# A change to a kernel

A Trainium2 kernel in raw Bass. Each change is traced through the code before it is run; then its result is given, and at the end why.

## The inputs

From the reference program:

~~~python
kernel_name = 'mk_decoder_postln_d1_seqx_r8_0cf0f8'
~~~

The reference program's inputs, by name, type and shape:

~~~text
x: float32 [4, 256, 256]
ctx_2048: float32 [4, 256, 256]
mask_Bx1xS2_ff0: float32 [4, 1, 256]
L0_attn_Wqkv: float32 [768, 256]
L0_attn_b_qkv: float32 [768]
L0_attn_Wout: float32 [256, 256]
L0_attn_b_out: float32 [256]
L0_ffn_w_fc: float32 [640, 256]
L0_ffn_w_proj: float32 [256, 640]
~~~

## The kernel

This version passes the check below. Parts that the changes do not touch are left out, as marked.

~~~python
from contextlib import ExitStack
import numpy as np
import concourse.bass as bass
from concourse import mybir
F32 = mybir.dt.float32
BF16 = mybir.dt.bfloat16
FP16 = mybir.dt.float16
I32 = mybir.dt.int32
ALU = mybir.AluOpType
ACT = mybir.ActivationFunctionType
AX = mybir.AxisListType
P = 128
B, S, D, H = 4, 256, 256, 16
HD = D // H
T = B * S
TB = T // P
DC = D // P
F = 640
FC = F // P
HALF = T // 2
HC = P // HD
# ... lines 22 to 24 left out
ROW_BIAS = HD * len(PRODUCTS)
ROW_MAX = ROW_BIAS + 3
ROWS = ROW_MAX + 3
TRI = P + 2 * P
MASKED = -1.0e9
LN_EPS = 1e-5
FP8_MAX = 448.0
FP8_EPS = 1e-12
EXPONENT = 0x7F800000
FP8_SMALLEST = 2.0 ** -6
H_SCALE = 0.25
BANK_SM, BANK_ST, BANK_O, BANK_Y = 0, 4, 6, 7
# ... lines 37 to 44 stand in the diff
                   alibi, out):
    es = ExitStack()
    with es:
        def sb(name, shape, dt=F32):
            return es.enter_context(nc.sbuf_tensor(name, shape, dt))
        def sem(name):
            return es.enter_context(nc.semaphore(name))
        xT = sb("xT", [P, DC, T])
        x_res = sb("x_res", [P, TB, D])
        wqk = sb("wqk", [P, DC, 4, P])
        bqk = sb("bqk", [P, 4])
        wv = sb("wv", [P, DC, D])
        bv = sb("bv", [P, D])
        bo = sb("bo", [P, D])
        wo = sb("wo", [P, DC, D])
        wfc = sb("wfc", [P, DC, F])
        wpj = sb("wpj", [P, FC, D])
        wfc_t = sb("wfc_t", [P, DC, F], FP16)
        wpj_t = sb("wpj_t", [P, FC, D], FP16)
        w_low = sb("w_low", [P, FC * D], FP16)
        kv_ctx = sb("kv_ctx", [P, TB, D])
        kv_q = sb("kv_q", [P, TB, D], BF16)
        maskb = sb("maskb", [P, B, D])
        ones_b = sb("ones_b", [3, T], BF16)
        ident = sb("ident", [P, P], BF16)
        ident_f = sb("ident_f", [P, P])
        mask_qk = sb("mask_qk", [P, 2, P], BF16)
        mask_kq = sb("mask_kq", [P, 2, P], BF16)
        qk_t = sb("qk_t", [P, 2, HALF])
        qk_r = sb("qk_r", [P, 2, HALF])
        parts = sb("parts", [P, 3, 2, B, DC * S], BF16)
        stack_q = sb("stack_q", [P, B * H * S], BF16)
# ... lines 77 to 81 left out
        negm_p = sb("negm_p", [P, 2, 2, P // HC, HC], BF16)
        negm_T = sb("negm_T", [3 * HC, 2, S], BF16)
# ... lines 84 to 88 left out
        r1 = x_res
# ... lines 90 to 97 left out
        sc = sb("sc", [P, 32])
        qe = sb("qe", [P, 2, 2 * D])
# ... lines 100 to 106 left out
        h_hi = over(stack_k, 0, [P, FC, T], FP16)
        h_lo = over(stack_k, FC * T, [P, FC, T], FP16)
        x_qT = over(stack_k, 2 * FC * T, [P, DC, T], BF16)
        x2_hi = over(stack_k, (2 * FC + DC) * T, [P, DC, T], FP16)
        x2_lo = over(stack_k, (2 * FC + 2 * DC) * T, [P, DC, T], FP16)
        x2 = over(parts, 0, [P, TB, D], F32)
        x1m = over(parts, 2 * TB * D, [P, TB, D], F32)
        y_out = over(parts, 4 * TB * D, [P, TB, D], F32)
        x1 = over(stack_q, 0, [P, TB, D], F32)
        x_q = over(stack_q, 2 * TB * D, [P, TB, D], BF16)
        hu, hs = qk_t, qk_r
        magic = xT[:].rearrange("p c (a n) -> p (c a) n", n=D)
# ... lines 119 to 125 stand in the diff
        bq_done = sem("bq_done")
        qk_mm, qk_f32, qk_p0, qk_r1, qk_p1, qk_p2 = (sem(n) for n in (
            "qk_mm", "qk_f32", "qk_p0", "qk_r1", "qk_p1", "qk_p2"))
        stacked = [sem(f"stacked_{b}") for b in range(B)]
        stack_ready = sem("stack_ready")
        stack_const = sem("stack_const")
        v_mm, v_done, vb_done = sem("v_mm"), sem("v_done"), sem("vb_done")
        smax_mm, smax_red, mparts, mT_mm, mT_done, mrows = (sem(n) for n in (
            "smax_mm", "smax_red", "mparts", "mT_mm", "mT_done", "mrows"))
        st_mm, exp_done, pv_mm, o_copied = (sem(n) for n in (
            "st_mm", "exp_done", "pv_mm", "o_copied"))
        ot_mm, rden_done, o_done, oT_mm, oT_done, y_mm, r1_done = (sem(n) for n in (
            "ot_mm", "rden_done", "o_done", "oT_mm", "oT_done", "y_mm", "r1_done"))
        stat_done, aggr_done = sem("stat_done"), sem("aggr_done")
        ve_done, pow_done, rstd_done = sem("ve_done"), sem("pow_done"), sem("rstd_done")
        x1_done, x1m_done = sem("x1_done"), sem("x1m_done")
# ... lines 142 to 151 stand in the diff
        f1_mm, hu_done, hs_done, hhi_done, hlo_done, f2_mm, r3_done, y_done = (sem(n) for n in (
            "f1_mm", "hu_done", "hs_done", "hhi_done", "hlo_done", "f2_mm", "r3_done", "y_done"))
        stored = sem("stored")
        def wait(eng, s, value):
            if isinstance(value, int) and value <= 0:
# ... lines 157 to 165 left out
        def cols(b, i, first, count):
            at = (b * H + i) * S + first
            return slice(at, at + count) if isinstance(b, int) else bass.ds(at, count)
# ... lines 169 to 172 left out
        def diag(bank):
            return ps[:, bank, :].rearrange("p (a c) -> p a c", c=2 * P)[:, :, 0:P]
        units = [(half, j) for half in range(2) for j in range(4)]
        def unit_part(n, i):
            half, j = units[n]
            return parts[:, i, j // 2, 2 * half:2 * half + 2, (j % 2) * S:(j % 2 + 1) * S]
        def head(i):
            return HC * (i % 2) + i // 2
        blk_ctx = es.enter_context(nc.Block())
# ... lines 182 to 199 stand in the diff
                sp.wait_ge(stacked[b], 12 * 16)
                sp.nop().then_inc(stack_ready, 1)
            out_v = out.rearrange("b (c p) n -> p (b c) n", p=P)
            for n in range(B - 1):
                sp.wait_ge(y_done, 2 * n + 2)
                sp.dma_start(out_v[:, 2 * n:2 * n + 2, :], y_out[:, 2 * n:2 * n + 2, :]).then_inc(stored, 16)
            for k in range(TB - 2, TB):
                sp.wait_ge(y_done, k + 1)
                sp.dma_start(out_v[:, k:k + 1, :], y_out[:, k:k + 1, :]).then_inc(stored, 16)
            sp.wait_ge(stored, 16 * (B + 1))
        @blk_ctx.gpsimd
        def _(pool):
# ... lines 212 to 216 left out
            nc.gpsimd.memset(negm_p[:], 0.0).then_inc(zeros, 1)
# ... lines 218 to 220 left out
            nc.gpsimd.memset(mask_qk[:], 0.0)
            nc.gpsimd.memset(mask_kq[:], 0.0)
            step(nc.gpsimd.memset(ident_f[:], 0.0))
            nc.gpsimd.affine_select(out=mask_qk[:], in_=mask_qk[:], compare_op=ALU.is_ge, fill=MASKED,
# ... lines 225 to 229 left out
            nc.gpsimd.tensor_copy(ident[:], ident_f[:]).then_inc(consts, 1)
# ... lines 231 to 233 left out
            pool.dma_start(stack_k[ROW_BIAS:ROW_BIAS + 3, :].rearrange("p (b n) -> p b n", b=B),
                           alibi.unsqueeze(1).to_broadcast([3, B, H * S])).then_inc(stack_const, 16)
            def third_part(n):
                pool.wait_ge(qk_p1, n + 1)
                nc.gpsimd.tensor_tensor(out=unit_part(n, 2), in0=qk_r[:, n % 2, :].rearrange("p (b t) -> p b t", b=2),
                                        in1=unit_part(n, 1), op=ALU.subtract).then_inc(qk_p2, 1)
# ... lines 240 to 244 left out
            def rstds(n, of=(0, 1)):
                first, last = of[0], of[-1]
                wait_apart(pool, aggr_done, 2 * n + last + 1)
                later = isinstance(n, int) and n >= B
                side = n % 2 if later else 0
                if later and n >= B + 2 and first == 0:
                    u = n - 2 - B
                    pool.wait_ge(x2_done if u < B else y_done, 2 * (u % B) + 2)
                nc.gpsimd.tensor_scalar(ve[:, side, first:last + 1], mv[:, side, first:last + 1, 1], LN_EPS, None,
                                        ALU.add).then_inc(ve_done, 1)
                if later:
                    nc.gpsimd.tensor_scalar(nmean[:, side, first:last + 1], mv[:, side, first:last + 1, 0], -1.0,
                                            None, ALU.mult)
                before = n + (1 if len(of) == 1 and first == 1 else 0)
                pool.wait_ge(ve_done, before + 1)
                nc.gpsimd.tensor_tensor(out=rstd[:, side, first:last + 1], in0=ve[:, side, first:last + 1],
                                        in1=expo[:, first:last + 1], op=ALU.pow)\
                    .then_inc(pow_done if later else rstd_done, 1)
                if later:
                    pool.wait_ge(pow_done, before - B + 1)
                    nc.gpsimd.tensor_tensor(out=nbias[:, side, first:last + 1], in0=nmean[:, side, first:last + 1],
                                            in1=rstd[:, side, first:last + 1], op=ALU.mult).then_inc(rstd_done, 1)
            def add_mask(b):
                pool.wait_ge(x1_done, 2 * b + 2)
                nc.gpsimd.tensor_tensor(out=x1m[:, 2 * b:2 * b + 2, :], in0=x1[:, 2 * b:2 * b + 2, :],
# ... lines 270 to 273 left out
            pool.wait_ge(ld["x"], 16)
            pool.wait_ge(ld["bo"], 16)
            nc.gpsimd.tensor_tensor(out=x_res[:], in0=x_res[:],
                                    in1=bo[:].unsqueeze(1).to_broadcast([P, TB, D]),
                                    op=ALU.add).then_inc(xres_done, 1)
            pool.wait_ge(wsum, 2)
            step(nc.gpsimd.partition_all_reduce(sc[:, 4:6], sc[:, 2:4], P, bass.bass_isa.ReduceOp.add))
            step(nc.gpsimd.tensor_scalar(sc[:, 14:16], sc[:, 4:6], 1.0 / (D * F), 1e-5, ALU.mult, ALU.max))
            nc.gpsimd.tensor_scalar(sc[:, 16:18], sc[:, 14:16], 0.7, None, ALU.mult)
            nc.gpsimd.tensor_scalar(sc[:, 18:20], sc[:, 14:16], -0.7, None, ALU.mult)
            step(nc.gpsimd.tensor_tensor(out=sc[:, 22:23], in0=sc[:, 14:15], in1=sc[:, 14:15], op=ALU.mult))
            step(nc.gpsimd.tensor_tensor(out=sc[:, 23:24], in0=sc[:, 22:23], in1=sc[:, 15:16], op=ALU.mult))
            nc.gpsimd.tensor_scalar(sc[:, 24:25], sc[:, 23:24], H_SCALE ** -2, None, ALU.mult)\
                .then_inc(tern_done, 1)
            def round_context(n):
# ... lines 289 to 291 left out
                nc.gpsimd.tensor_tensor(out=kv_q[:, 2 * n:2 * n + 2, :], in0=k2, in1=m2, op=ALU.subtract)\
                    .then_inc(kvq_done, 1)
            def body(b, prev, nxt):
                if not prev:
                    round_context(0)
                    round_context(1)
# ... lines 298 to 304 stand in the diff
                if prev:
                    rstds(b - 1)
            body(0, False, True)
            with pool.Fori(1, B - 1) as b:
                body(b, True, True)
            body(B - 1, True, False)
            add_mask(B - 2)
            rstds(B - 1)
# ... lines 313 to 320 stand in the diff
                pool.wait_ge(hs_done, n + 1)
                nc.gpsimd.tensor_scalar(h_hi[:, hc, half * HALF:(half + 1) * HALF], hs[:, n % 2, :], 1.0, 0.0,
                                        ALU.mult, ALU.add).then_inc(hhi_done, 1)
            for n in range(2 * FC):
                hidden_high(n)
            for n in range(2 * B, 3 * B - 1):
                rstds(n)
            rstds(3 * B - 1, (0,))
            rstds(3 * B - 1, (1,))
        @blk_ctx.scalar
        def _(act):
            act.dma_start(bqk[:], b_qk).then_inc(ld["bqk"], 16)
# ... lines 333 to 340 stand in the diff
                act.wait_ge(qk_mm, n + 1)
                wait(act, qk_r1, n - 1)
                nc.scalar.activation(qk_t[:, n % 2, :], ps[:, 4 + n % 4, :], ACT.Identity, bias=bqk[:, j:j + 1],
                                     scale=HD ** -0.5 if j < 2 else 1.0).then_inc(qk_f32, 1)
# ... lines 345 to 362 stand in the diff
            act.wait_ge(wsum, 1)
            sum_weights(wpj, 3)
            def exps(b, p):
                for i in (2 * p, 2 * p + 1):
# ... lines 367 to 369 left out
                    nc.scalar.activation(pT[:, i % P_SLOTS, :], ps[:, BANK_ST + i % 2, 0:TRI], ACT.Exp)\
                        .then_inc(exp_done, 1)
            def copy_o(b, i):
                act.wait_ge(pv_mm, b * GROUPS + 2 * i + 2)
                wait(act, ot_mm, b * 2)
                nc.scalar.activation(o_raw[:, 2 * i:2 * i + 2, :].rearrange("p g q -> p (g q)"),
                                     ps[:, BANK_O, :], ACT.Copy).then_inc(o_copied, 1)
            def copy_oT(b):
                act.wait_ge(oT_mm, b + 1)
# ... lines 379 to 388 stand in the diff
                                     v_nat[:, blocks(b), :].rearrange("p k (h d) -> p k h d", h=H), ACT.Copy)\
                    .then_inc(vb_done, 1)
            def body(b, prev, nxt):
                for p in range(PAIRS):
# ... lines 393 to 395 left out
                    if p == 2:
                        send_max(b, 1)
                        copy_values(b)
                    if p == 4 and prev:
                        copy_oT(b - 1)
                    if p == 5:
# ... lines 402 to 408 stand in the diff
            body(0, False, True)
            with act.Fori(1, B - 1) as b:
                body(b, True, True)
            body(B - 1, True, False)
            copy_o(B - 1, 1)
            act.wait_ge(y_mm, B - 1)
            for i in range(2):
                act.wait_ge(oT_mm, B + i)
                nc.scalar.activation(oT[:, :, i * P:(i + 1) * P],
                                     ps[:, BANK_SM + 2 + i, 0:D].rearrange("p (c q) -> p c q", c=DC), ACT.Copy)\
                    .then_inc(oT_done, 1)
            def turned(n):
                act.wait_ge(xqT_mm, n + 1)
                nc.scalar.activation(x_qT[:, :, n * S:(n + 1) * S],
                                     ps[:, n % 2, 0:S].bitcast(BF16).rearrange("p (c t) -> p c t", c=DC),
                                     ACT.Copy).then_inc(xqT_done, 1)
# ... lines 425 to 430 left out
            def x2_high(n):
                act.wait_ge(x2T_mm, n + 1)
                nc.scalar.activation(x2_hi[:, :, n * S:(n + 1) * S],
                                     ps[:, 4 + n % 2, :].rearrange("p (c t) -> p c t", c=DC), ACT.Copy)\
                    .then_inc(x2hi_done, 1)
            def hidden(n):
                act.wait_ge(f1_mm, n + 1)
                nc.scalar.activation(hu[:, n % 2, :], ps[:, F1_BANKS[n % 4], :], ACT.Relu, scale=H_SCALE)\
                    .then_inc(hu_done, 1)
                act.wait_ge(hu_done, n + 1)
                wait(act, hlo_done, n - 1)
                nc.scalar.activation(hs[:, n % 2, :], hu[:, n % 2, :], ACT.Square).then_inc(hs_done, 1)
            for n in range(B + 2):
                if n >= 2:
                    norm(x2, n - 2, B + n - 2, x2_done)
                    if n == B + 1:
                        hidden(1)
# ... lines 448 to 450 left out
                if n == B:
                    hidden(0)
            for n in range(2, 2 * FC):
                hidden(n)
# ... lines 455 to 457 left out
        def _(dve):
# ... lines 459 to 464 left out
            dve.wait_ge(ld["bqk"], 16)
            v.tensor_scalar(bqk[:, 0:2], bqk[:, 0:2], HD ** -0.5, None, ALU.mult).then_inc(bq_done, 1)
            def qk_parts(n):
                wait(dve, qk_p2, n - 1)
# ... lines 469 to 476 stand in the diff
                    dve.wait_ge(ld["bv"], 16)
                v.tensor_tensor(out=v_nat[:, 2 * n:2 * n + 2, :],
                                in0=ps[:, n, :].rearrange("p (k n) -> p k n", k=2),
                                in1=bv[:].unsqueeze(1).to_broadcast([P, 2, D]), op=ALU.add)\
                    .then_inc(v_done, 1)
            def fp8_scale(amax, scale, inverse, done):
                step(v.tensor_scalar(sc[:, 20:21], amax, FP8_EPS, None, ALU.max))
                step(v.reciprocal(sc[:, 21:22], sc[:, 20:21]))
                v.tensor_scalar(scale, sc[:, 21:22], FP8_MAX, None, ALU.mult).then_inc(done, 1)
                v.tensor_scalar(inverse, sc[:, 20:21], 1.0 / FP8_MAX, None, ALU.mult).then_inc(done, 1)
            def rounding(dst, y):
                step(v.tensor_scalar(dst.bitcast(I32), y.bitcast(I32), EXPONENT, None, ALU.bitwise_and))
                return v.tensor_scalar(dst, dst, FP8_SMALLEST, 1.5 * 2.0 ** 20, ALU.max, ALU.mult)
            for n in range(4):
                qk_parts(n)
            dve.wait_ge(ld["ctx"], 16)
            v.tensor_reduce(sc[:, 0:1], kv_ctx[:].rearrange("p a n -> p (a n)"), AX.X, ALU.max,
# ... lines 494 to 497 left out
            fp8_scale(sc[:, 1:2], sc[:, 8:9], sc[:, 9:10], ctx_scaled)
            def row_max(b, p):
# ... lines 500 to 504 left out
                bank = BANK_SM + 2 * (p % 2)
# ... lines 506 to 508 left out
            def max_parts(b, half):
                done = 6 * (2 * b + half)
                dve.wait_ge(smax_red, b * PAIRS + 4 * half + 4)
                wait(dve, mT_mm, 2 * b + half - 1)
                if isinstance(b, int) and b == 0 and half == 0:
                    dve.wait_ge(zeros, 1)
# ... lines 515 to 530 left out
            def copy_max(b, half):
                dve.wait_ge(mT_mm, 2 * b + half + 1)
                wait(dve, mrows, 16 * (2 * b + half - 1))
                v.tensor_copy(negm_T[:, half, :], ps[0:3 * HC, MT_BANK[half], TRI:512].bitcast(BF16))\
                    .then_inc(mT_done, 1)
            def normalise(b, i, bank):
# ... lines 537 to 541 left out
                for c in range(DC):
                    last = v.tensor_tensor(out=o_nrm[:, i, c * P:(c + 1) * P].rearrange("p (h d) -> p h d", d=HD),
# ... lines 544 to 546 left out
                last.then_inc(o_done, 1)
            def add_residual(b):
                dve.wait_ge(y_mm, b + 1)
                v.tensor_tensor(out=r1[:, blocks(b), :], in0=ps[:, BANK_Y, :].rearrange("p (k n) -> p k n", k=2),
                                in1=x_res[:, blocks(b), :], op=ALU.add).then_inc(r1_done, 1)
# ... lines 552 to 562 left out
            def statistics(rows, n, parity, summed, count):
                wait_apart(dve, summed, count)
# ... lines 565 to 567 left out
            def first_norm(b):
                dve.wait_ge(rstd_done, b + 1)
                for i in range(2):
                    v.tensor_scalar(x1[:, block(b, i), :], r1[:, block(b, i), :], mv[:, 0, i, 0:1],
                                    rstd[:, 0, i:i + 1], ALU.subtract, ALU.mult).then_inc(x1_done, 1)
                dve.wait_ge(x1_done, 2 * b + 2)
                v.tensor_reduce(amax[:, b:b + 1] if isinstance(b, int) else amax[:, bass.ds(b, 1)],
                                x1[:, blocks(b), :], AX.XY, ALU.max, apply_absolute_value=True).then_inc(b_max, 1)
            def ternarise(i):
                w2, wt2 = ((wfc, wfc_t), (wpj, wpj_t))[i]
                w2, wt2 = w2[:].rearrange("p a n -> p (a n)"), wt2[:].rearrange("p a n -> p (a n)")
                dve.wait_ge(tern_done, 1 + i)
                step(v.tensor_scalar(w_low[:], w2, sc[:, 18 + i:19 + i], None, ALU.is_lt))
                v.scalar_tensor_tensor(wt2, w2, sc[:, 16 + i:17 + i], w_low[:], ALU.is_gt, ALU.subtract)\
                    .then_inc(tern_done, 1)
            def context_magic(n):
                dve.wait_ge(kv_scaled, n + 1)
                k2 = kv_ctx[:, 2 * n:2 * n + 2, :]
                step(v.tensor_scalar(k2, k2, FP8_MAX, -FP8_MAX, ALU.min, ALU.max))
                rounding(magic[:, 2 * n:2 * n + 2, :], kv_ctx[:, 2 * n:2 * n + 2, :]).then_inc(kv_magic, 1)
            def body(b, prev, nxt):
                for p in range(PAIRS):
                    if prev and p == 2:
                        normalise(b - 1, 0, BANK_Y)
                        normalise(b - 1, 1, BANK_O)
                    if nxt:
# ... lines 594 to 596 left out
                    if nxt and p == 3:
                        max_parts(b + 1, 0)
                    if nxt and p == 4:
                        copy_max(b + 1, 0)
                    if nxt and p == 7:
                        max_parts(b + 1, 1)
                    if prev and p == 5:
                        add_residual(b - 1)
                    if prev and p == 7:
# ... lines 606 to 613 stand in the diff
                row_max(0, p)
                if p == 3:
# ... lines 616 to 623 stand in the diff
            with dve.Fori(1, B - 1) as b:
                body(b, True, True)
            body(B - 1, True, False)
            normalise(B - 1, 0, BANK_SM)
            normalise(B - 1, 1, BANK_SM + 1)
            for i in range(2):
                k = 2 * (B - 1) + i
                dve.wait_ge(y_mm, B + i)
                v.tensor_tensor(out=r1[:, k, :], in0=ps[:, BANK_ST + i, 0:D], in1=x_res[:, k, :], op=ALU.add)\
# ... lines 633 to 637 left out
            dve.wait_ge(b_max, B)
            v.tensor_reduce(sc[:, 10:11], amax[:], AX.X, ALU.max).then_inc(x_max, 1)
            dve.wait_ge(x_all, 1)
            fp8_scale(sc[:, 11:12], sc[:, 12:13], sc[:, 13:14], xs_done)
            dve.wait_ge(xs_done, 1)
            def unit(a, n):
# ... lines 644 to 652 stand in the diff
                    v.tensor_scalar(m.bitcast(I32), y.bitcast(I32), EXPONENT, None, ALU.bitwise_and)\
                        .then_inc(q_step, 1)
                elif k == 2:
                    v.tensor_scalar(m, m, FP8_SMALLEST, 1.5 * 2.0 ** 20, ALU.max, ALU.mult).then_inc(q_step, 1)
                elif k == 3:
                    v.scalar_tensor_tensor(y, y, -FP8_MAX, m, ALU.max, ALU.add).then_inc(q_step, 1)
                else:
                    v.tensor_tensor(out=unit(x_q, n), in0=y, in1=m, op=ALU.subtract).then_inc(xq_done, 1)
            def cross_residual(n, k):
                if k == 0:
                    dve.wait_ge(xa_mm, n + 1)
                    dve.wait_ge(x1m_done, n + 1)
                    v.scalar_tensor_tensor(unit(r1, n), ps[:, 2 + n % 2, :], sc[:, 25:26], unit(x1m, n),
                                           ALU.mult, ALU.add).then_inc(r2_done, 1)
                elif k == 1:
                    dve.wait_ge(r2_done, n + 1)
                    sums_of_block(lambda i: r1[:, 2 * n + i, :], B + n, 0)
                elif k == 2:
# ... lines 671 to 673 left out
            def x2_low(n):
                dve.wait_ge(x2hi_done, n + 1)
                v.tensor_tensor(out=x2_lo[:, :, n * S:(n + 1) * S],
                                in0=ps[:, 4 + n % 2, :].rearrange("p (c t) -> p c t", c=DC),
                                in1=x2_hi[:, :, n * S:(n + 1) * S], op=ALU.subtract).then_inc(x2lo_done, 1)
            def hidden(n):
                half, hc = divmod(n, FC)
                dve.wait_ge(hhi_done, n + 1)
                v.tensor_tensor(out=h_lo[:, hc, half * HALF:(half + 1) * HALF], in0=hs[:, n % 2, :],
                                in1=h_hi[:, hc, half * HALF:(half + 1) * HALF], op=ALU.subtract)\
                    .then_inc(hlo_done, 1)
            def last_residual(n):
                dve.wait_ge(f2_mm, n + 1)
                v.scalar_tensor_tensor(unit(r1, n), ps[:, 2 + n, :], sc[:, 24:25], unit(x2, n),
                                       ALU.mult, ALU.add).then_inc(r3_done, 1)
                statistics(lambda i: r1[:, 2 * n + i, :], 2 * B + n, (2 * B + n) % 2, r3_done, n + 1)
            for n in range(B + 2):
# ... lines 691 to 694 left out
                        cross_residual(n - 1, 0)
                if 1 <= n < B + 1:
                    for k in range(1, 4):
                        cross_residual(n - 1, k)
                if n == 0:
# ... lines 700 to 714 stand in the diff
                dve.wait_ge(f2_mm, B + i)
                v.scalar_tensor_tensor(r1[:, 2 * n + i, :], ps[:, LAST_BANKS[i], i * D:(i + 1) * D], sc[:, 24:25],
                                       x2[:, 2 * n + i, :], ALU.mult, ALU.add).then_inc(r3_done, 1)
                dve.wait_ge(r3_done, B + i)
                sums_of_block(lambda i: r1[:, 2 * n + i, :], 3 * B - 1, i)
                aggregate(3 * B - 1, (3 * B - 1) % 2, (i,))
        @blk_ctx.tensor
        def _(pe):
# ... lines 723 to 740 stand in the diff
            pe.wait_ge(ld["xT1"], 16)
            for n in range(TB // 2):
                for i in range(2):
                    k = 2 * n + i
                    for c in range(DC):
                        last = mm(ps[:, n, i * D:(i + 1) * D], xT[:, c, k * P:(k + 1) * P], wv[:, c, :],
                                  start=(c == 0), stop=(c == DC - 1))
                last.then_inc(v_mm, 1)
            def score_max(b, p):
                wait(pe, smax_red, b * PAIRS + p - 1)
                if p == 6:
                    pe.wait_ge(mT_done, 2 * b + 1)
                if p == 3:
                    wait(pe, mT_done, 2 * b)
                for e in range(2):
                    i, bank = 2 * p + e, BANK_SM + 2 * (p % 2) + e
                    mm(diag(bank), ident[:], mask_qk[:], start=True, stop=False, skip_group_check=True)
                    mm(ps[:, bank, 0:P], stack_q[0:ROW_MAX, cols(b, i, 0, P)], stack_k[0:ROW_MAX, cols(b, i, 0, P)],
                       start=False, stop=False, skip_group_check=True)
                    last = mm(ps[:, bank, P:TRI], stack_q[0:ROW_MAX, cols(b, i, P, P)],
                              stack_k[0:ROW_MAX, cols(b, i, 0, S)], start=False, stop=True, skip_group_check=True)
                last.then_inc(smax_mm, 1)
            def scores(b, p):
                if p % 4 == 0:
                    pe.wait_ge(mrows, 16 * (2 * b + p // 4 + 1))
                for i in (2 * p, 2 * p + 1):
                    wait(pe, exp_done, b * H + i - 1)
                    bank = BANK_ST + i % 2
                    mm(diag(bank), ident[:], mask_kq[:], start=True, stop=False, skip_group_check=True)
                    mm(ps[:, bank, 0:S], stack_k[0:ROWS, cols(b, i, 0, P)], stack_q[0:ROWS, cols(b, i, 0, S)],
                       start=False, stop=False, skip_group_check=True)
                    mm(ps[:, bank, S:TRI], stack_k[0:ROWS, cols(b, i, P, P)], stack_q[0:ROWS, cols(b, i, P, P)],
                       start=False, stop=True, skip_group_check=True).then_inc(st_mm, 1)
            def max_to_rows(b, half):
                pe.wait_ge(mparts, 6 * (2 * b + half + 1))
                spare = ps[:, MT_BANK[half], TRI:512]
                for i in range(2):
                    last = nc.tensor.transpose(spare[:, i * P // 2:(i + 1) * P // 2].bitcast(BF16),
                                               negm_p[:, half, i, :, :].rearrange("p a h -> p (a h)"), ident[:])
                last.then_inc(mT_mm, 1)
            def values(b, g):
# ... lines 782 to 788 stand in the diff
                o = (g % 2) * S
                for k in range(2):
                    for j in range(4):
                        prob = pT[:, (4 * g + j) % P_SLOTS, :]
                        last = mm(ps[32 * j:32 * j + 32, BANK_O, o + k * P:o + S],
                                  v_ones[:, k, head(4 * g + j), :],
                                  prob[:, 0:S] if k == 0 else prob[:, S:TRI], start=(k == 0), stop=(k == 1),
                                  skip_group_check=True)
                last.then_inc(pv_mm, 1)
            def queries_down(b, i, bank):
                if i == 0:
                    pe.wait_ge(o_copied, 2 * b + 2)
                if isinstance(b, int) and b == B - 1 and i == 0:
                    pe.wait_ge(mT_done, 2 * B)
                for g in range(GROUPS):
                    last = nc.tensor.transpose(ps[:, bank, g * P:(g + 1) * P],
                                               o_raw[:, g, i * P:(i + 1) * P], ident_f[:])
                last.then_inc(ot_mm, 1)
            def features_down(b):
                pe.wait_ge(o_done, 2 * b + 2)
                for i in range(2):
                    for c in range(DC):
                        last = nc.tensor.transpose(ps[:, BANK_Y, c * S + i * P:c * S + (i + 1) * P],
                                                   o_nrm[:, i, c * P:(c + 1) * P], ident_f[:])
                last.then_inc(oT_mm, 1)
            def project(b):
                pe.wait_ge(oT_done, b + 1)
                for i in range(2):
                    for c in range(DC):
                        last = mm(ps[:, BANK_Y, i * D:(i + 1) * D], oT[:, c, i * P:(i + 1) * P], wo[:, c, :],
                                  start=(c == 0), stop=(c == DC - 1))
                last.then_inc(y_mm, 1)
            def body(b, prev, nxt):
                for p in range(PAIRS):
                    scores(b, p)
                    if p == 0 and prev and nxt:
# ... lines 825 to 827 left out
                    if nxt:
# ... lines 829 to 833 left out
                    if p == 4 and nxt:
                        max_to_rows(b + 1, 0)
                    if p == 0 and prev:
                        values(b - 1, 3)
                    if p == 1 and prev:
                        queries_down(b - 1, 0, BANK_Y)
                        queries_down(b - 1, 1, BANK_O)
# ... lines 841 to 858 stand in the diff
            with pe.Fori(1, B - 1) as b:
                body(b, True, True)
            body(B - 1, True, False)
            values(B - 1, 3)
            queries_down(B - 1, 0, BANK_SM)
            queries_down(B - 1, 1, BANK_SM + 1)
            for i in range(2):
                pe.wait_ge(o_done, 2 * (B - 1) + i + 1)
                for c in range(DC):
                    last = nc.tensor.transpose(ps[:, BANK_SM + 2 + i, c * P:(c + 1) * P],
                                               o_nrm[:, i, c * P:(c + 1) * P], ident_f[:])
                last.then_inc(oT_mm, 1)
            for i in range(2):
                pe.wait_ge(oT_done, B + i)
                for c in range(DC):
                    last = mm(ps[:, BANK_ST + i, 0:D], oT[:, c, i * P:(i + 1) * P], wo[:, c, :],
                              start=(c == 0), stop=(c == DC - 1))
                last.then_inc(y_mm, 1)
            pe.wait_ge(kvq_done, 4)
            pe.wait_ge(r1_done, B + 1)
            def turn_values(n):
                pe.wait_ge(xq_done, n + 1)
                wait(pe, xqT_done, n - 1)
                tr = ps[:, n % 2, 0:S].bitcast(BF16)
                for i in range(2):
                    for c in range(DC):
                        last = nc.tensor.transpose(tr[:, c * S + i * P:c * S + (i + 1) * P],
                                                   x_q[:, 2 * n + i, c * P:(c + 1) * P], ident[:])
                last.then_inc(xqT_mm, 1)
            def cross(n):
                pe.wait_ge(xqT_done, n + 1)
                wait(pe, r2_done, n - 1)
                for i in range(2):
                    k = 2 * n + i
                    for c in range(DC):
                        last = mm(ps[:, 2 + n % 2, i * D:(i + 1) * D], x_qT[:, c, k * P:(k + 1) * P],
                                  kv_q[:, 2 * n + c, :], start=(c == 0), stop=(c == DC - 1))
                last.then_inc(xa_mm, 1)
            def turn_x2(n):
                pe.wait_ge(x2_done, 2 * n + 2)
                wait(pe, x2lo_done, n - 1)
                for i in range(2):
                    for c in range(DC):
                        last = nc.tensor.transpose(ps[:, 4 + n % 2, c * S + i * P:c * S + (i + 1) * P],
                                                   x2[:, 2 * n + i, c * P:(c + 1) * P], ident_f[:])
                last.then_inc(x2T_mm, 1)
            def hidden(n):
                half, hc = divmod(n, FC)
                if hc == 0:
                    pe.wait_ge(x2lo_done, 2 * half + 2)
                wait(pe, hu_done, n - 3)
                for c in range(DC):
                    for part in (x2_hi, x2_lo):
                        last = mm(ps[:, F1_BANKS[n % 4], :], wfc_t[:, c, hc * P:(hc + 1) * P],
                                  part[:, c, half * HALF:(half + 1) * HALF],
                                  start=(c == 0 and part is x2_hi), stop=(c == DC - 1 and part is x2_lo))
                last.then_inc(f1_mm, 1)
            def back(n):
# ... lines 917 to 943 stand in the diff
                        hidden(m)
            pe.wait_ge(r2_done, 4)
            for n in range(EARLY, 2 * FC):
                hidden(n)
            for n in range(B):
                back(n)
def kernel(x, ctx_2048, mask_Bx1xS2_ff0, L0_attn_Wqkv, L0_attn_b_qkv, L0_attn_Wout, L0_attn_b_out,
# ... lines 951 to 955 left out
    x, ctx, mask, wqkv, bqkv, wout, bout, wfc, wproj = (_np.asarray(a) for a in (
        x, ctx_2048, mask_Bx1xS2_ff0, L0_attn_Wqkv, L0_attn_b_qkv, L0_attn_Wout, L0_attn_b_out,
        L0_ffn_w_fc, L0_ffn_w_proj))
    w_qk = wqkv[:2 * D].reshape(4, HC, HD, D).transpose(3, 0, 2, 1).reshape(D, 4 * P)
    b_qk = bqkv[:2 * D].reshape(4, HC, HD).transpose(2, 1, 0).reshape(P, 4)
    slopes = 1.0 / 2.0 ** (_np.arange(1, H + 1, dtype=_np.float32) * _np.float32(8.0 / H))
    alibi = _np.arange(1 - S, 1, dtype=_np.float32)[None, :] * slopes.astype(_np.float32)[:, None]
    alibi = alibi.reshape(DC, HC, S).transpose(1, 0, 2).reshape(H * S)
    alibi_parts = _np.zeros((3, H * S), dtype=_mybir.dt.np(BF16))
    for part in range(3):
        alibi_parts[part] = alibi
        alibi = alibi - alibi_parts[part].astype(_np.float32)
    arrays = {
        "x_nat": x, "x_tr": x.reshape(T, D).T, "ctx_in": ctx, "mask_in": mask, "w_qk": w_qk, "b_qk": b_qk,
        "w_v": wqkv[2 * D:].T, "b_v": bqkv[2 * D:], "w_out": wout.T, "b_out": bout,
        "w_fc": wfc.T, "w_proj": wproj.T, "alibi": alibi_parts,
# ... lines 972 to 980 left out
~~~

## The check

Each version is built for the chip and then run in the instruction-level simulator with its race detector on. The run must end, and the outputs must be finite and agree with the reference within bounds. A version can fail by a data race, a semaphore race, a deadlock, NaN or inf, wrong values, a read of memory that it has not written, or a refusal by the build. The simulator fills memory that was never written with NaN and refuses most reads of bytes that still belong to an earlier tile. The race detector takes semaphore waits and drains, with what follows from them, as order. Queue order serves between TensorE's matmuls and transposes, except in the row-tile case below; on another engine it does not order a compute instruction's write after an earlier compute instruction's read, whatever the distance. It also counts as data races, when nothing orders them, two engines on one PSUM bank and 32-partition quadrant, reads included; two matmuls from different row tiles of one tiling mode into one bank and quadrant; and two Pool instructions in which different Q7 cores both read or both write the same 16 partitions, the cores being counted from each operand's start partition. A wait on an engine's compute instruction covers its earlier compute instructions. Most reads of SBUF or PSUM bytes last written under another tensor's name are refused, padding included.

## Change 1, to the kernel above

~~~diff
--- before.py
+++ after.py
@@ -37,8 +37,13 @@
 MT_BANK = (1, 3)
 F1_BANKS = (6, 7, 0, 1)
 LAST_BANKS = (5, 0)
-WARM = (34, 5, 2)
-WARM_UP = 20
+WARM_START = 20
+WARM_MAXIMA = 4
+WARM_SCALE = 68
+WARM_TURNED = 4
+WARM_UNIT = 10
+MAGIC_PAIRS = (2, 3)
+RESIDUAL_AT = 3
 EARLY = 4
 P_SLOTS = 8
 def decoder_kernel(nc, x_nat, x_tr, ctx_in, mask_in, w_qk, b_qk, w_v, b_v, w_out, b_out, w_fc, w_proj,
@@ -119,7 +124,7 @@
         xy = kv_ctx
         ps = es.enter_context(nc.psum_tensor("ps", [P, 8, 512], F32))
         ld = {n: sem("ld_" + n) for n in (
-            "xT0", "xT1", "wqk", "bqk", "x", "wv", "bv", "bo", "wo", "wfc", "wpj", "ctx", "mask")}
+            "xT0", "xT1", "wq0", "wqk", "bqk", "x", "wv", "bv", "bo", "wo", "wfc", "wpj", "ctx", "mask")}
         zeros, consts = sem("zeros"), sem("consts")
         pool_step = sem("pool_step")
         xres_done = sem("xres_done")
@@ -142,10 +147,10 @@
         dve_step = sem("dve_step")
         ctx_max, ctx_all, x_max, x_all, xs_done = (sem(n) for n in (
             "ctx_max", "ctx_all", "x_max", "x_all", "xs_done"))
-        wsum, wall = sem("wsum"), sem("wall")
+        wsum = sem("wsum")
         kvq_done, tern_done, ctx_scaled, kv_scaled, kv_magic = (sem(n) for n in (
             "kvq_done", "tern_done", "ctx_scaled", "kv_scaled", "kv_magic"))
-        b_max, q_step = sem("b_max"), sem("q_step")
+        b_max, q_step, x_scaled = sem("b_max"), sem("q_step"), sem("x_scaled")
         xq_done, xqT_mm, xqT_done, xa_mm, r2_done = (sem(n) for n in (
             "xq_done", "xqT_mm", "xqT_done", "xa_mm", "r2_done"))
         x2_done, x2T_mm, x2hi_done, x2lo_done = (sem(n) for n in ("x2_done", "x2T_mm", "x2hi_done", "x2lo_done"))
@@ -182,18 +187,23 @@
         @blk_ctx.sync
         def _(sp):
             xt_v = x_tr.rearrange("(c p) t -> p c t", p=P)
-            sp.dma_start(wqk[:], w_qk.rearrange("(c p) n -> p c n", p=P)).then_inc(ld["wqk"], 16)
+            wqk_v = w_qk.rearrange("(c p) (j n) -> p c j n", p=P, j=4)
+            sp.dma_start(wqk[:, :, 0, :], wqk_v[:, :, 0, :]).then_inc(ld["wq0"], 16)
             sp.dma_start(xT[:, :, 0:HALF], xt_v[:, :, 0:HALF]).then_inc(ld["xT0"], 16)
+            sp.dma_start(wqk[:, :, 1:4, :], wqk_v[:, :, 1:4, :]).then_inc(ld["wqk"], 16)
             sp.dma_start(xT[:, :, HALF:T], xt_v[:, :, HALF:T]).then_inc(ld["xT1"], 16)
-            sp.dma_start(wo[:], w_out.rearrange("(c p) n -> p c n", p=P)).then_inc(ld["wo"], 16)
-            sp.dma_start(x_res[:], x_nat.rearrange("b (c p) n -> p (b c) n", p=P)).then_inc(ld["x"], 16)
-            sp.dma_start(bo[:], b_out.partition_broadcast(P)).then_inc(ld["bo"], 16)
             for b in range(B):
                 for qk, stack in ((0, stack_q), (1, stack_k)):
                     for g, pair in sorted(enumerate(PRODUCTS), key=lambda product: product[1][qk]):
                         sp.wait_ge((qk_p0, qk_p1, qk_p2)[pair[qk]], 4 * (b // 2) + 2 * qk + 2)
                         sp.dma_start(stack[HD * g:HD * (g + 1), cols(b, 0, 0, H * S)],
                                      parts[:, pair[qk], qk, b, :]).then_inc(stacked[b], 16)
+                if b == 0:
+                    sp.dma_start(x_res[:], x_nat.rearrange("b (c p) n -> p (b c) n", p=P)).then_inc(ld["x"], 16)
+                    sp.dma_start(bo[:], b_out.partition_broadcast(P)).then_inc(ld["bo"], 16)
+                    sp.dma_start(wfc[:], w_fc.rearrange("(c p) n -> p c n", p=P)).then_inc(ld["wfc"], 16)
+                    sp.dma_start(wpj[:], w_proj.rearrange("(c p) n -> p c n", p=P)).then_inc(ld["wpj"], 16)
+                    sp.dma_start(wo[:], w_out.rearrange("(c p) n -> p c n", p=P)).then_inc(ld["wo"], 16)
             sp.dma_start(maskb[:], mask_in.rearrange("b a n -> (a b) n").partition_broadcast(P))\
                 .then_inc(ld["mask"], 16)
             for b in range(2, B):
@@ -298,7 +308,6 @@
                 if not nxt:
                     round_context(2)
                     round_context(3)
-                if not nxt:
                     pool.wait_ge(ld["mask"], 16)
                     add_mask(0)
                     add_mask(1)
@@ -313,8 +322,15 @@
             pool.wait_ge(x_max, 1)
             nc.gpsimd.partition_all_reduce(sc[:, 11:12], sc[:, 10:11], P, bass.bass_isa.ReduceOp.max)\
                 .then_inc(x_all, 1)
+            def scale_x1(n):
+                pool.wait_ge(xs_done, 1)
+                nc.gpsimd.tensor_scalar(xy[:, 2 * n:2 * n + 2, :], x1[:, 2 * n:2 * n + 2, :], sc[:, 12:13], FP8_MAX,
+                                        ALU.mult, ALU.min).then_inc(x_scaled, 1)
+            for n in range(1, B):
+                scale_x1(n)
+            rstds(B)
             add_mask(B - 1)
-            for n in range(B, 2 * B):
+            for n in range(B + 1, 2 * B):
                 rstds(n)
             def hidden_high(n):
                 half, hc = divmod(n, FC)
@@ -333,8 +349,8 @@
             act.dma_start(wv[:], w_v.rearrange("(c p) n -> p c n", p=P)).then_inc(ld["wv"], 16)
             act.dma_start(bv[:], b_v.partition_broadcast(P)).then_inc(ld["bv"], 16)
             act.dma_start(kv_ctx[:], ctx_in.rearrange("b (c p) n -> p (b c) n", p=P)).then_inc(ld["ctx"], 16)
-            act.dma_start(wfc[:], w_fc.rearrange("(c p) n -> p c n", p=P)).then_inc(ld["wfc"], 16)
-            act.dma_start(wpj[:], w_proj.rearrange("(c p) n -> p c n", p=P)).then_inc(ld["wpj"], 16)
+            act.wait_ge(zeros, 1)
+            nc.scalar.activation(sc[:, 31:32], negm_p[:, 0, 0, 0, 0:1], ACT.Exp)
             act.wait_ge(bq_done, 1)
             def qk_first(n):
                 half, j = units[n]
@@ -345,18 +361,30 @@
                 act.wait_ge(qk_f32, n + 1)
                 nc.scalar.activation(unit_part(n, 0), qk_t[:, n % 2, :].rearrange("p (b t) -> p b t", b=2),
                                      ACT.Copy).then_inc(qk_p0, 1)
+            def qk_second(n):
+                act.wait_ge(qk_r1, n + 1)
+                nc.scalar.activation(unit_part(n, 1), qk_r[:, n % 2, :].rearrange("p (b t) -> p b t", b=2),
+                                     ACT.Copy).then_inc(qk_p1, 1)
+            def send_max(b, half):
+                act.wait_ge(mT_done, 2 * b + half + 1)
+                act.dma_start(stack_q[ROW_MAX:ROW_MAX + 3, cols(b, HC * half, 0, HC * S)], negm_T[:, half, :])\
+                    .then_inc(mrows, 16)
             def sum_weights(w, col):
                 nc.scalar.activation(pT[:].rearrange("p a n -> p (a n)")[:, 0:FC * D],
                                      w[:].rearrange("p a n -> p (a n)"), ACT.Abs,
                                      accum_out=sc[:, col:col + 1]).then_inc(wsum, 1)
-            for n in range(4):
+            for n in range(8):
                 qk_first(n)
-            for n in range(4, 8):
-                qk_first(n)
+                if n % 4 > 0:
+                    qk_second(n - 1)
+                if n == 3:
+                    qk_second(n)
             act.wait_ge(ctx_scaled, 1)
             for n in range(B):
                 nc.scalar.activation(kv_ctx[:, 2 * n:2 * n + 2, :], kv_ctx[:, 2 * n:2 * n + 2, :], ACT.Copy,
                                      scale=sc[:, 8:9]).then_inc(kv_scaled, 1)
+            qk_second(7)
+            send_max(0, 0)
             act.wait_ge(ld["wfc"], 16)
             sum_weights(wfc, 2)
             act.wait_ge(ld["wpj"], 16)
@@ -379,10 +407,6 @@
                 wait(act, y_mm, b)
                 nc.scalar.activation(oT[:].rearrange("p c q -> p (c q)"), ps[:, BANK_Y, :], ACT.Copy)\
                     .then_inc(oT_done, 1)
-            def send_max(b, half):
-                act.wait_ge(mT_done, 2 * b + half + 1)
-                act.dma_start(stack_q[ROW_MAX:ROW_MAX + 3, cols(b, HC * half, 0, HC * S)], negm_T[:, half, :])\
-                    .then_inc(mrows, 16)
             def copy_values(b):
                 wait(act, pv_mm, b * GROUPS)
                 nc.scalar.activation(v_ones[:, :, :, 0:HD],
@@ -402,7 +426,6 @@
                         copy_o(b, 0)
                         if nxt:
                             send_max(b + 1, 0)
-            send_max(0, 0)
             act.wait_ge(v_done, 4)
             act.wait_ge(consts, 2)
             act.wait_ge(wsum, 2)
@@ -469,8 +492,6 @@
                 t3, r3 = (a[:, n % 2, :].rearrange("p (b t) -> p b t", b=2) for a in (qk_t, qk_r))
                 dve.wait_ge(qk_p0, n + 1)
                 v.tensor_tensor(out=r3, in0=t3, in1=unit_part(n, 0), op=ALU.subtract).then_inc(qk_r1, 1)
-                dve.wait_ge(qk_r1, n + 1)
-                v.tensor_copy(unit_part(n, 1), r3).then_inc(qk_p1, 1)
             def values_out(n):
                 dve.wait_ge(v_mm, n + 1)
                 if n == 0:
@@ -606,8 +627,8 @@
                         first_norm(b - 1)
                     if not prev and p in (4, 6):
                         context_magic(p // 2 - 2)
-                    if not nxt and p in (1, 3):
-                        context_magic(2 + p // 2)
+                    if not nxt and p in MAGIC_PAIRS:
+                        context_magic(2 + MAGIC_PAIRS.index(p))
                     if not nxt and p == 5:
                         ternarise(0)
             for p in range(PAIRS):
@@ -616,8 +637,8 @@
                     max_parts(0, 0)
                 if p == 4:
                     copy_max(0, 0)
-                if p % 2 == 0:
-                    qk_parts(4 + p // 2)
+                if p < 3 or p == 4:
+                    qk_parts(4 + min(p, 3))
             max_parts(0, 1)
             body(0, False, True)
             dve.wait_ge(xres_done, 1)
@@ -644,9 +665,11 @@
                 return a[:, 2 * n:2 * n + 2, :].rearrange("p a n -> p (a n)")
             def quantise(n, k):
                 x, y, m = unit(x1, n), unit(xy, n), qe[:, n % 2, :]
-                if k > 0:
-                    dve.wait_ge(q_step, 4 * n + k)
-                if k == 0:
+                if k == 1 and n > 0:
+                    dve.wait_ge(x_scaled, n)
+                elif k > 0:
+                    dve.wait_ge(q_step, 3 * n + k)
+                if k == 0 and n == 0:
                     v.tensor_scalar(y, x, sc[:, 12:13], FP8_MAX, ALU.mult, ALU.min).then_inc(q_step, 1)
                 elif k == 1:
                     wait(dve, xq_done, n - 1)
@@ -700,15 +723,16 @@
                     dve.wait_ge(xs_done, 2)
                     step(v.tensor_tensor(out=sc[:, 25:26], in0=sc[:, 13:14], in1=sc[:, 9:10], op=ALU.mult))
                 if n == B + 1:
-                    for m in range(2):
-                        hidden(m)
+                    hidden(0)
                 if n >= 2:
                     x2_low(n - 2)
                 if n == B:
                     ternarise(1)
-            for n in range(2, 2 * FC):
+            for n in range(1, 2 * FC):
                 hidden(n)
-            for n in range(B - 1):
+                if n == 2 * FC - RESIDUAL_AT:
+                    last_residual(0)
+            for n in range(1, B - 1):
                 last_residual(n)
             n = B - 1
             for i in range(2):
@@ -723,18 +747,23 @@
             mm = nc.tensor.matmul
             pe.wait_ge(zeros, 1)
             idle = negm_p[:, 0].rearrange("p i a h -> p (i a h)")
-            for n in range(WARM_UP):
+            for n in range(WARM_START):
                 mm(ps[:, n % 4, 0:2 * P], idle[:, 0:P], idle, start=True, stop=True)
-            pe.wait_ge(ld["wqk"], 16)
+            def keep_warm(count, bank):
+                for n in range(count):
+                    mm(ps[:, bank, 0:2 * P], ident[:], mask_qk[:], start=True, stop=True)
             def project_qk(n):
                 half, j = units[n]
                 if j == 0:
                     pe.wait_ge(ld[f"xT{half}"], 16)
+                if n == 1:
+                    pe.wait_ge(ld["wqk"], 16)
                 wait(pe, qk_f32, n - 3)
                 for c in range(DC):
                     last = mm(ps[:, 4 + n % 4, :], wqk[:, c, j, :], xT[:, c, half * HALF:(half + 1) * HALF],
                               start=(c == 0), stop=(c == DC - 1))
                 last.then_inc(qk_mm, 1)
+            pe.wait_ge(ld["wq0"], 16)
             for n in range(4):
                 project_qk(n)
             pe.wait_ge(ld["wv"], 16)
@@ -782,7 +811,6 @@
                 pe.wait_ge(exp_done, b * H + 4 * g + 4)
                 if g == 0:
                     pe.wait_ge(vb_done, b + 1)
-                if g == 0:
                     wait(pe, o_done, 2 * b)
                 if g == 2:
                     pe.wait_ge(o_copied, 2 * b + 1)
@@ -841,18 +869,19 @@
                     if p == 3 and prev:
                         features_down(b - 1)
             project_qk(4)
-            project_qk(5)
             pe.wait_ge(consts, 3)
             pe.wait_ge(stacked[0], 12 * 16)
             pe.wait_ge(stack_const, 3 * 16)
             pe.wait_ge(v_done, 4)
             for p in range(PAIRS):
                 score_max(0, p)
-                if p in (1, 3):
-                    project_qk(6 + p // 2)
+                if p in (1, 2, 3):
+                    project_qk(4 + p)
                 if p == 4:
                     max_to_rows(0, 0)
-            pe.wait_ge(qk_f32, 8)
+                    pe.wait_ge(qk_f32, 8)
+                if p >= 4:
+                    keep_warm(WARM_MAXIMA, BANK_Y)
             pe.wait_ge(stacked[1], 12 * 16)
             pe.wait_ge(ld["wo"], 16)
             body(0, False, True)
@@ -917,27 +946,23 @@
                 pe.wait_ge(tern_done, 3)
                 pe.wait_ge(hlo_done, FC * (n // 2 + 1))
                 for i in range(2):
-                    k = 2 * n + i
+                    k, bank = 2 * n + i, LAST_BANKS[i] if n == B - 1 else 2 + n
                     for hc in range(FC):
                         for part in (h_hi, h_lo):
-                            last = mm(ps[:, LAST_BANKS[i] if n == B - 1 else 2 + n, i * D:(i + 1) * D], part[:, hc, k * P:(k + 1) * P],
+                            last = mm(ps[:, bank, i * D:(i + 1) * D], part[:, hc, k * P:(k + 1) * P],
                                       wpj_t[:, hc, :], start=(hc == 0 and part is h_hi),
                                       stop=(hc == FC - 1 and part is h_lo))
                     if i == 1 or n == B - 1:
                         last.then_inc(f2_mm, 1)
-            def keep_warm(count):
-                for n in range(count):
-                    mm(ps[:, F1_BANKS[0], :], ident[:], kv_q[:, 0:2, :].rearrange("p a n -> p (a n)"),
-                       start=True, stop=True)
-            keep_warm(WARM[0])
+            keep_warm(WARM_SCALE, F1_BANKS[0])
             for n in range(B + 2):
                 if n >= 2:
                     turn_x2(n - 2)
                 if n < B:
                     turn_values(n)
-                    keep_warm(WARM[2])
+                    keep_warm(WARM_TURNED, F1_BANKS[0])
                     cross(n)
-                    keep_warm(WARM[1])
+                    keep_warm(WARM_UNIT, F1_BANKS[0])
                 if n == B:
                     pe.wait_ge(tern_done, 2)
                     for m in range(EARLY):
~~~

### Trace

1. Hunks in order.
   - Constants: `WARM`, `WARM_UP` become `WARM_START`, `WARM_MAXIMA`, `WARM_SCALE`, `WARM_TURNED`, `WARM_UNIT`; `MAGIC_PAIRS`, `RESIDUAL_AT` are new.
   - Semaphores: `wq0` and `x_scaled` are added, `wall` dropped.
   - Sync: the `wqk` load is split; `x_res`, `bo`, `wfc`, `wpj`, `wo` load after the b=0 stack copies.
   - Pool: a merged `if`; `scale_x1(1..3)` writes `xy`; `rstds(B)` precedes `add_mask(B - 1)`.
   - ACT: an early Exp into `sc[:, 31:32]`; `qk_second` takes over the middle part; `send_max(0, 0)` moves up.
   - DVE: the middle part leaves `qk_parts`; pairs are rescheduled; `quantise` gets new branches and `q_step` counts; `hidden` and `last_residual` are reordered.
   - PE: warm matmuls go to banks 7 and 6; `project_qk` is rescheduled; `back` is only rewritten.

2. Split load. Unit 0 has j=0 and reads `wqk[:, c, 0, :]` after `ld["wq0"]`; n==1 waits `ld["wqk"]` before j=1..3. Units 4 to 7 come later on PE. Both DMA sides are [128, 2, 128] and [128, 2, 3, 128]. Every column read has its own wait.

3. Early Exp. It reads `negm_p` after `act.wait_ge(zeros, 1)`, whose memset carries the increment. Could `max_parts` overwrite `negm_p` beneath that read? DVE first waits `qk_p0` in `qk_parts`, incremented by later ACT instructions; that wait covers the Exp. Column 31 is inside the 32 columns and has no other printed user.

4. Middle part on ACT. `qk_second(n)` waits `qk_r1 >= n + 1`, reads `qk_r[:, n % 2]` and increments `qk_p1`. Overwriting that slot needs `wait(dve, qk_p2, n - 1)`: for unit 2, `third_part(0)`, which itself waited `qk_p1 >= 1`. Both readers of the slot are therefore done. `qk_first(2)` needs `qk_r1 >= 1`, so `qk_t` slot 0 is free.

5. Does the second half deadlock? ACT runs first(4); first(5), second(4); first(6), second(5); first(7), second(6). DVE runs units 4, 5, 6 after maxima 0, 1, 2 and unit 7 after pair 4. PE issues projections 5, 6, 7 after pairs 1, 2, 3. First(7) needs `qk_mm` 8 and `qk_r1` 6; unit 5 supplies the latter after pair 1. `copy_max(0, 0)` on DVE needs `mT_mm` 1, and `max_to_rows(0, 0)` stands before PE's `pe.wait_ge(qk_f32, 8)`. Then second(7) gets `qk_r1` 8, and `send_max(0, 0)` gets `mT_done` 1. The printed order has no cycle.

6. Warm matmuls in bank 7 during pairs 4 to 7. Units 3 and 7 used that bank, and ACT's reads are covered by `qk_f32` 8 before the first warm write. `ident` and `mask_qk` follow `consts` 3. The final warm matmuls write bank 6 after `r1_done` B+1, past `copy_o(3, 1)`. `hidden(0)` takes bank 6 at n==B, after the last n<B warm call. No collision there.

7. Moved sync loads. For b=0 and 1 the largest threshold is 4, met by units 0 to 3. `wfc` and `wpj` therefore arrive without waiting on unit 7. `wo` is still awaited before `body(0, False, True)`.

8. `scale_x1`. It waits `xs_done` 1, so `sc[:, 12:13]` is present. It overwrites `kv_ctx`, which `round_context` read on Pool: is that write ordered? DVE waits `x_all`, a later Pool instruction, before producing `xs_done`, so the chain covers those reads. `rstds(B)` before `add_mask(3)` needs only residual 0, whose mask rows are already made; residual 3 needs `x1m_done` 4 much later.

9. `quantise`, unit 0. k=0 gives `q_step` 1; k=1 waits 1, gives 2; k=2 waits 2, gives 3; k=3 waits 3, gives 4; k=4 waits 4 and gives `xq_done` 1. Unit 1 from k=1: `x_scaled` 1, `q_step` 5; k=2 waits 3+2=5, gives 6; k=3 waits 6, gives 7; k=4 waits 7. Unit 3's k=2 waits 11, which is 4+3+3+1. The totals agree.

10. What does k=0 do for n=1? The chain is now `if k == 0 and n == 0`, `elif k == 1`, `elif k == 2`, `elif k == 3`, `else`. With k=0, n=1 the first test fails and the call falls into `else`: `v.tensor_tensor(out=unit(x_q, n), in0=y, in1=m, op=ALU.subtract).then_inc(xq_done, 1)`. Neither wait branch applies, since `k == 1` and `k > 0` are both false.

11. Is that call made? The caller's lines are left out and unaltered. Before the change, k=0 was the only printed branch scaling x1 into `xy`, and it was needed for every unit. No printed or changed line calls it elsewhere or drops it. The unchanged caller therefore still emits k=0 for n=1, 2, 3.

12. Consequences at n=1.
   - DVE reads `xy[:, 2:4, :]`, which Pool writes in `scale_x1(1)`; the first DVE wait on `x_scaled` comes only at k=1. Nothing orders that read against the Pool write.
   - It reads `qe[:, 1, :]`, then k=1 writes the same bytes: `wait(dve, xq_done, 0)` is no wait, and the wait on `x_scaled` does not cover that read, so this is a write after a read on DVE that no semaphore orders.
   - `xq_done` becomes 2 early, so `turn_values(1)` passes `pe.wait_ge(xq_done, n + 1)` and PE may read `x_q` while k=4 has yet to write it.
   - `qe[:, 1, :]` has no earlier printed writer, so NaN may also enter `x_q`. Left-out lines could use that buffer, so this is less firm.

13. Remaining places. `last_residual(0)` after `hidden(7)` needs `f2_mm` 1. PE's `hidden(9)` needs `hu_done` 6, and `back(0)` needs `hlo_done` 5 and `tern_done` 3; all are available. It reads bank 2, away from F1's banks 6, 7, 0, 1. `MAGIC_PAIRS.index` yields units 2 and 3 as before.

14. Weighing. The stray subtraction is emitted three times on every schedule. Its unordered accesses to `xy`, `qe` and `x_q` exist whatever the timing. NaN from an unwritten `qe` slot is the rival symptom, and wrong values would follow behind either. The forecast is a data race, first between Pool's `scale_x1(1)` and DVE's k=0 read of unit 1.

Verdict before the run: it fails with a data race (chance of passing: 7 in 100).

### Result

The version read memory that it had not written, or went out of bounds.

~~~text
RuntimeError: Attempt to read data for sbuf tensor qe (id: 52) accessed memory that's uninitialized
~~~

## Trying a fix

Steps 10 and 12 found this fault: tensor `qe` is the `m` operand that a `k == 0` call with `n == 1` subtracts, slot 1, still unwritten. Calls with `k == 0` and `n > 0` must emit nothing, so the test on `n` belongs inside the `k == 0` branch.

~~~diff
--- before.py
+++ after.py
@@ -670,6 +670,7 @@
                 elif k > 0:
                     dve.wait_ge(q_step, 3 * n + k)
-                if k == 0 and n == 0:
-                    v.tensor_scalar(y, x, sc[:, 12:13], FP8_MAX, ALU.mult, ALU.min).then_inc(q_step, 1)
+                if k == 0:
+                    if n == 0:
+                        v.tensor_scalar(y, x, sc[:, 12:13], FP8_MAX, ALU.mult, ALU.min).then_inc(q_step, 1)
                 elif k == 1:
                     wait(dve, xq_done, n - 1)
~~~

With the nested test, `k == 0` emits nothing for units 1 to 3, and `k == 1` fills `qe` before any read. `xq_done` rises once per unit, and the `q_step` waits of 5, 8 and 11 match one increment from unit 0 and three per unit. The remaining risk is a fault hidden behind this one, in the moved loads, the early `send_max(0, 0)` or the reordered `rstds(B)`; the printed waits appear to cover each of them. Chance of passing: 88 in 100.

The patched version passed the check.

The pass bears out the cause and shows no second fault. It rests on `k == 0` calls for later units, which stand in left-out lines; the result fits them, and no run tested each moved hunk alone. The nested test cures the fault, since the stray subtraction and its increment are no longer emitted. It adds no wait and gives up no part of the change. The patched version was not run on a chip.

## Why change 1 failed

The rule is the code's branch order: a call refused by a narrowed condition goes on down the chain and ends in a bare `else`, whose instruction was meant for another `k`. The simulator's refusal of unwritten bytes reports it. Before the change, `if k == 0:` caught every unit.

Results on a chip could be wrong too: the subtraction writes stale data into `x_q`, and `turn_values` may transpose it.

The trace in hindsight. Steps 10 to 12 reached the faulty call, and the wrong turn is in the ranking of step 14: "The forecast is a data race, first between Pool's `scale_x1(1)` and DVE's k=0 read of unit 1." Step 12 had already noted that slot 1 "has no earlier printed writer", then called it "less firm" and expected NaN.

Listing the printed uses would have made it firmer, though not certain while lines are left out: one allocation, one view in `quantise`, and writes only at k=1 and k=2. This operand is unwritten at the read on every schedule, so the ground that the races "exist whatever the timing" held for this read as well. Expecting NaN also overlooked that the check names such a read as its own failure.

The races of step 12 follow from the printed waits, but no run reported them. The patched version lacks the stray instruction, so it has none of them. The counts in steps 5, 7, 9 and 13 hold on recounting.

To carry over. When a condition is added to one branch of an if/elif chain that ends in a bare `else`, run the excluded case through the chain and check whether each operand of the instruction it now emits has been written. If one has not, rank that read ahead of the races the same instruction creates with later accesses.
